# A change to a kernel

A Trainium2 kernel in raw Bass for eight cores. Each change is traced through the code before it is run; then its result is given, and at the end why.

## The inputs

From the reference program:

~~~python
kernel_name = 'mk_prb_d1_jaxref_4096_321ca8'
def setup_inputs(seed: int = 0):
    np.random.seed(seed)
    _w = jnp.asarray
    def _L0_attn_setup():
        import jax, jax.numpy as jnp
        import numpy as np
        H = 4096
        NH = 32
        QR = 1536
        KVR = 512
        RD = 64
        ND = 128
        VD = 128
        QK = RD + ND
        EPS = 1e-06
        THETA = 10000.0
        B, S = (2, 1024)
        def rmsnorm(x, w):
            norm = jnp.sqrt(jnp.sum(x * x, axis=-1, keepdims=True)) * x.shape[-1] ** (-0.5)
            return x / (norm + EPS) * w
        def rope_cos_sin(seq_len):
            inv_freq = 1.0 / THETA ** (jnp.arange(0, RD, 2, dtype=jnp.float32) / RD)
            t = jnp.arange(seq_len, dtype=jnp.float32)
            freqs = jnp.outer(t, inv_freq)
            emb = jnp.concatenate([freqs, freqs], -1)
            return (jnp.cos(emb), jnpp_cos_sin_dummy() if False else jnp.sin(emb))
        def rotate_half(x):
            x1, x2 = jnp.split(x, 2, axis=-1)
            return jnp.concatenate([-x2, x1], axis=-1)
        key = jax.random.key(seed)
        ks = jax.random.split(key, 8)
        sc = 0.02
        return {'hidden_states': jax.random.normal(ks[0], (B, S, H), jnp.float32), 'w_qa': jax.random.normal(ks[1], (H, QR), jnp.float32) * sc, 'g_qa': jnp.ones((QR,), jnp.float32), 'w_qb': jax.random.normal(ks[2], (QR, NH * QK), jnp.float32) * sc, 'w_kva': jax.random.normal(ks[3], (H, KVR + RD), jnp.float32) * sc, 'g_kva': jnp.ones((KVR,), jnp.float32), 'w_kvb': jax.random.normal(ks[4], (KVR, NH * (ND + VD)), jnp.float32) * sc, 'w_o': jax.random.normal(ks[5], (NH * VD, H), jnp.float32) * sc}
    _L0_attn_in = _L0_attn_setup()
    def _L0_ffn_setup():
        import jax, jax.numpy as jnp
        import numpy as np
        OUT, IN, RANK = (4096, 4096, 1024)
        B, T = (4, 4096)
        key = jax.random.key(seed)
        kx, ku, ks, kv = jax.random.split(key, 4)
        x = jax.random.normal(kx, (B, T, IN), dtype=jnp.float32)
        U = jax.random.normal(ku, (OUT, RANK), dtype=jnp.float32) / np.sqrt(OUT)
        S = jax.random.uniform(ks, (RANK,), dtype=jnp.float32, minval=0.1, maxval=10.0)
        S = jnp.sort(S)[::-1]
        V = jax.random.normal(kv, (IN, RANK), dtype=jnp.float32) / np.sqrt(IN)
        return {'x': x, 'U': U, 'S': S, 'V': V}
    _L0_ffn_in = _L0_ffn_setup()
    _d = {
        "L0_attn_hidden_states": _L0_attn_in["hidden_states"],
        "L0_attn_w_qa": _L0_attn_in["w_qa"],
        "L0_attn_g_qa": _L0_attn_in["g_qa"],
        "L0_attn_w_qb": _L0_attn_in["w_qb"],
        "L0_attn_w_kva": _L0_attn_in["w_kva"],
        "L0_attn_g_kva": _L0_attn_in["g_kva"],
        "L0_attn_w_kvb": _L0_attn_in["w_kvb"],
        "L0_attn_w_o": _L0_attn_in["w_o"],
        "L0_ffn_U": _L0_ffn_in["U"],
        "L0_ffn_S": _L0_ffn_in["S"],
        "L0_ffn_V": _L0_ffn_in["V"],
    }
    _x0 = _d["L0_attn_hidden_states"]
    _d["L0_attn_hidden_states"] = jax.random.normal(jax.random.fold_in(jax.random.key(seed), 1), (2, 4096, 4096), dtype=_x0.dtype)
    del _x0
    return _d
~~~

## The kernel

This version passes the check below. Parts that the changes do not touch are left out, as marked.

~~~python
import math
import numpy as np
from contextlib import ExitStack
import concourse.bass as bass
import concourse.mybir as mybir
from concourse.bass_utils import run_bass_kernel_spmd
F32 = mybir.dt.float32
BF16 = mybir.dt.bfloat16
AF = mybir.ActivationFunctionType
ALU = mybir.AluOpType
AX = mybir.AxisListType
D, QR, KVR, NH, RANK = 4096, 1536, 512, 32, 1024
TO, TB = 1024, 4096
RD, ND, VD = 64, 128, 128
DC, QRC, KVC, RC = D // 128, QR // 128, KVR // 128, RANK // 128
TSB, TSO, NQC, KS, NJ = TB // 128, TO // 128, TO // 512, TB // 128, D // 512
KVW, HW, KW = KVR + RD, ND + RD, ND + VD
EPS_LN, EPS_RMS = 1e-5, 1e-6
SCALE = (ND + RD) ** (-0.5)
NW = QRC + RC
NB, BT = TB // 256, 256
NSLOT = 5
KVH = 290
KVP = 2 * KVH
T0 = TSB - TSO
def build_program():
    nc = bass.Bass("TRN2", target_bir_lowering=False)
    def din(name, shape):
        return nc.dram_tensor(name, list(shape), F32, kind="ExternalInput").ap()
    xb = din("xb", (NB, 128, DC * BT))
    x = din("x", (TO, D))
    wcols = din("wcols", (NW, 128, DC * 128))
    g_qa = din("g_qa", (QR,))
    w_qb = din("w_qb", (QR, NH * HW))
    w_kva = din("w_kva", (128, DC * KVW))
    g_kva = din("g_kva", (KVR,))
    w_kvb = din("w_kvb", (KVR, NH * KW))
    w_o = din("w_o", (NJ, 128, NH * 512))
    uT_in = din("uT", (NJ, 128, RC * 512))
    Sv = din("Sv", (RANK,))
    tabs = din("tabs", (NB, 128, 256))
    ident = din("ident", (128, 128))
    perm2 = din("perm2", (128, 128))
# ... lines 44 to 46 left out
    out = nc.dram_tensor("out", [TO, D], F32, kind="ExternalOutput").ap()
    oT_st = nc.dram_tensor("oT_st", [NH, 128, TO], BF16, kind="Internal").ap()
    with ExitStack() as top:
        E = top.enter_context
        def sem(name):
            return E(nc.semaphore(name))
        def at(name, shape, dt, kb):
            return nc.alloc_sbuf_tensor_at(name, shape, dt, offset=16512 + int(kb * 1024))
# ... lines 55 to 67 left out
        NCONST = len(const_vals) + 6
        k_cnT = at("k_cnT", [128, KVC * TB], BF16, 2.53125)
# ... lines 70 to 87 left out
        X = at("X", [128, NSLOT * DC * BT], BF16, 90.53125)
        tab = at("tab", [128, NB * 256], BF16, 170.53125)
        wcol = [at(f"wcol{i}", [128, DC * 128], BF16, (178.53125, 186.53125, 154.53125, 162.53125)[i])
                for i in range(4)]
        mrB = at("mrB", [128, 2 * TO], F32, 194.53125)
        g_kvaB = at("g_kvaB", [128, KVR], F32, 202.53125)
        cwB = at("cwB", [128, KVP], F32, 204.53125)
        knopeT = [at("knopeT0", [128, TB], BF16, 154.53125), at("knopeT1", [128, TB], BF16, 90.53125)]
        V1h = [at("V1h0", [128, TB], BF16, 162.53125), at("V1h1", [128, TB], BF16, 98.53125)]
        PT = [at(f"PT{i}", [128, 1024], BF16, 106.53125 + 2 * i) for i in range(4)]
        qnopeT = [at(f"qnopeT{i}", [128, TO], BF16, 114.53125 + 2 * i) for i in range(2)]
        qropeM = [at(f"qropeM{i}", [65, TO], BF16, 118.53125 + 2 * i) for i in range(2)]
        qr = at("qr", [128, TO], BF16, 122.53125)
        qcos = at("qcos", [128, TO], BF16, 124.53125)
        qsin = at("qsin", [128, TO], BF16, 126.53125)
# ... lines 103 to 108 left out
        lnl = at("lnl", [128, 512], F32, 147.53125)
        rl = at("rl", [128, 512], F32, 149.53125)
        kdiag = at("kdiag", [128, 128], BF16, 151.53125)
        kmax = at("kmax", [128, 1], F32, 151.78125)
        wqn = [at(f"wqn{i}", [128, QRC * ND], BF16, 170.53125 + 8 * i) for i in range(2)]
        wqr = [at(f"wqr{i}", [128, QRC * 128], BF16, 173.53125 + 8 * i) for i in range(2)]
        wkvb = [at(f"wkvb{i}", [128, KVC * KW], BF16, 176.53125 + 8 * i) for i in range(2)]
        oTs = [at(f"oTs{i}", [128, TO], BF16, 194.53125 + 2 * i) for i in range(2)]
        oTq = at("oTq", [128, 12 * TO], BF16, 46.53125)
        oTk = at("oTk", [128, 16 * TO], BF16, 2.53125)
        oTc = at("oTc", [128, 2 * TO], BF16, 34.53125)
        wo_buf = [at("wo0", [128, NH * 512], BF16, 154.53125), at("wo1", [128, NH * 512], BF16, 90.53125)]
        uT = [at("uT0", [128, RC * 512], BF16, 186.53125), at("uT1", [128, RC * 512], BF16, 122.53125)]
        xres = [at(f"xres{i}", [128, 512], F32, 130.53125 + 2 * i) for i in range(2)]
        stage = [at(f"stage{i}", [128, 512], F32, 134.53125 + 2 * i) for i in range(2)]
        s_ps = [E(nc.psum_tensor(f"sps{i}", [128, 1024], F32)) for i in range(2)]
        av_ps = [E(nc.psum_tensor(f"avps{i}", [128, 512], F32)) for i in range(2)]
        f_ps = [E(nc.psum_tensor(f"fps{i}", [128, 512], F32)) for i in range(2)]
# ... lines 127 to 140 left out
        d_cq = sem("d_cq")
        t_q, s_sq, v_raw, t_ssq = sem("t_q"), sem("s_sq"), sem("v_raw"), sem("t_ssq")
        s_rt, v_ra, v_re, v_ri, v_rB = sem("s_rt"), sem("v_ra"), sem("v_re"), sem("v_ri"), sem("v_rB")
        t_h, v_h = sem("t_h"), sem("v_h")
        d_wqn = [sem(f"d_wqn{i}") for i in range(2)]
        d_wqr = [sem(f"d_wqr{i}") for i in range(2)]
        d_wkv = [sem(f"d_wkv{i}") for i in range(2)]
        t_k, s_k, s_ksq, t_ks = sem("t_k"), sem("s_k"), sem("s_ksq"), sem("t_ks")
        v_kx, v_kd, t_kb, v_kg = sem("v_kx"), sem("v_kd"), sem("t_kb"), sem("v_kg")
        t_qn, v_qn, s_qsn = sem("t_qn"), sem("v_qn"), sem("s_qsn")
        t_qr, v_qr, s_qsr, v_qc = sem("t_qr"), sem("v_qr"), sem("s_qsr"), sem("v_qc")
        t_pm, v_pm, v_rot = sem("t_pm"), sem("v_pm"), sem("v_rot")
        d_qra, d_qrb = sem("d_qra"), sem("d_qrb")
        t_qq, v_row = sem("t_qq"), sem("v_row")
        t_v, s_v = sem("t_v"), sem("s_v")
        t_s, s_exp, t_av, v_add = sem("t_s"), sem("s_exp"), sem("t_av"), sem("v_add")
# ... lines 157 to 160 left out
        d_wo0 = [sem(f"d_wo0_{i}") for i in range(4)]
        d_u = [sem(f"d_u{i}") for i in range(2)]
        d_xr = [sem(f"d_xr{i}") for i in range(2)]
        d_out = [sem(f"d_out{i}") for i in range(2)]
        t_out, v_out = sem("t_out"), sem("v_out")
        NST = 32
        def adds_done(g):
            return 15 * (g // 16) + max(g % 16, 1)
        def pairs(t):
            return t // 2 + 1
        QUNITS = [(0, 0), (1, 0), (2, 0), (0, 1), (1, 1), (2, 1)]
        QUNITS += [(c, hf) for c in range(3, QRC) for hf in range(NQC)]
        NQU = len(QUNITS)
        def chunk_done(e, i):
            if i < QRC:
                e.wait_ge(t_q, QUNITS.index((i, 1)) + 1)
            else:
                e.wait_ge(t_h, 2 * (i - QRC) + 2)
        def xslot(b):
            return (3 + b) % NSLOT
        def block_landed(e, b):
            e.wait_ge(d_x[xslot(b)], 32 * math.ceil(b / NSLOT))
        Xv = X[:].rearrange("p (s c n) -> p s c n", s=NSLOT, c=DC)
        def heads_stored(e, n):
            e.wait_ge(d_os[0], 16 * (n // 2))
            e.wait_ge(d_os[1], 16 * (n // 2))
        def store(e, n):
            j, tc, pb = n // TSO, n % TSO, n % 2
            e.wait_ge(v_out, n + 1)
            e.dma_start(out=out[tc * 128:(tc + 1) * 128, j * 512:(j + 1) * 512], in_=stage[pb][:]
                        ).then_inc(d_out[pb], 16)
        def sync_program(e):
            e.dma_start(out=ident_f32[:], in_=ident[:, :]).then_inc(d_c32, 16)
            e.dma_start(out=g_kvaB[:], in_=g_kva[None, :].broadcast_to((128, KVR))).then_inc(d_c32, 16)
            e.dma_start(out=g_qaT[:], in_=g_qa.rearrange("(c p) -> p c", p=128),
                        allow_slow_non_contiguous=True).then_inc(d_c32, 16)
            e.dma_start(out=SvT[:], in_=Sv.rearrange("(c p) -> p c", p=128),
                        allow_slow_non_contiguous=True).then_inc(d_c32, 16)
            for h in range(-1, NH):
                t = h + 1
                if h >= 1 and h % 2 == 0:
                    e.wait_ge(t_s, h * NST)
                    e.dma_start(out=qropeM[1][0:64, :], in_=qrot[64:128, :]).then_inc(d_qrb, 16)
                if h == 0:
# ... lines 205 to 208 left out
                if t < NH and t % 2 == 0:
                    e.wait_ge(v_rot, pairs(t))
                    if h >= 1:
                        e.wait_ge(t_s, h * NST)
                    e.dma_start(out=qropeM[0][0:64, :], in_=qrot[0:64, :]).then_inc(d_qra, 16)
                if h == NH - 2:
                    e.wait_ge(t_qn, NH * 2)
                    for k in range(3):
                        heads_stored(e, 4 * k + 4)
                        e.dma_start(out=oTq[:, 4 * k * TO:(4 * k + 4) * TO].rearrange("p (c n) -> p c n", c=4),
                                    in_=oT_st[4 * k:4 * k + 4, :, :].rearrange("c p n -> p c n")).then_inc(d_ot[k], 16)
            e.wait_ge(t_v, NH * 8)
            for k in range(3, 7):
                heads_stored(e, 4 * k + 4)
                e.dma_start(out=oTk[:, (4 * k - 12) * TO:(4 * k - 8) * TO].rearrange("p (c n) -> p c n", c=4),
                            in_=oT_st[4 * k:4 * k + 4, :, :].rearrange("c p n -> p c n")).then_inc(d_ot[k], 16)
            e.wait_ge(v_rot, NH // 2)
            heads_stored(e, 30)
# ... lines 227 to 242 left out
        def gpsimd_program(e):
# ... lines 244 to 260 left out
                    e.wait_ge(t_kv, 2 * (b - NSLOT) + 2)
                e.dma_start(out=Xv[:, s, :, :], in_=xb[b, :, :].rearrange("p (c n) -> p c n", c=DC)
                            ).then_inc(d_x[s], 16)
                e.dma_start(out=tab[:, b * 256:b * 256 + 256], in_=tabs[b, :, :]).then_inc(d_x[s], 16)
            def attention_weights(t):
                wb = t % 2
                e.dma_start(out=wkvb[wb][:].rearrange("p (c m) -> p c m", c=KVC),
                            in_=w_kvb[:, t * KW:(t + 1) * KW].rearrange("(c p) m -> p c m", p=128)
                            ).then_inc(d_wkv[wb], 16)
                e.dma_start(out=wqn[wb][:].rearrange("p (c m) -> p c m", c=QRC),
                            in_=w_qb[:, t * HW:t * HW + ND].rearrange("(c p) m -> p c m", p=128)
                            ).then_inc(d_wqn[wb], 16)
            def rotary_weights(k):
                for v in range(2):
                    e.dma_start(out=wqr[k % 2][:].rearrange("p (c m) -> p c m", c=QRC)[:, :, v * 64:v * 64 + 64],
                                in_=w_qb[:, (2 * k + v) * HW + ND:(2 * k + v) * HW + HW].rearrange("(c p) m -> p c m", p=128)
                                ).then_inc(d_wqr[k % 2], 16)
            for i in range(NW):
                if i == 2:
                    e.wait_ge(t_kv, 24)
                if i >= 4:
                    chunk_done(e, i - 4)
                e.dma_start(out=wcol[i % 4][:], in_=wcols[i, :, :]).then_inc(d_wcol[i % 4], 16)
                if i == 8:
                    e.wait_ge(v_kro, TSB)
                    attention_weights(0)
                    rotary_weights(0)
                if i == 18:
                    e.wait_ge(t_ssq, NQU)
                    e.dma_start(out=cosQ[:], in_=cosq[:, :]).then_inc(d_cq, 16)
                    e.dma_start(out=sinQ[:], in_=sinq[:, :]).then_inc(d_cq, 16)
            for t in range(1, NH):
                if t == 1:
                    chunk_done(e, 16)
                else:
                    e.wait_ge(t_v, (t - 1) * 8)
                attention_weights(t)
                if t % 2 == 0:
                    k = t // 2
                    if k >= 2:
                        e.wait_ge(t_qr, (k - 1) * 2)
                    rotary_weights(k)
            e.dma_start(out=uT[0][:], in_=uT_in[0, :, :]).then_inc(d_u[0], 16)
            e.wait_ge(t_v, NH * 8)
            e.wait_ge(t_av, (NH - 1) * NST)
            for k in range(4):
                c = slice(8 * k * 512, (8 * k + 8) * 512)
                e.dma_start(out=wo_buf[0][:, c], in_=w_o[0, :, c]).then_inc(d_wo0[k], 16)
            for j in range(1, NJ):
                wb = j % 2
                if j == 1:
                    e.wait_ge(t_av, NH * NST)
                    e.wait_ge(v_ls, 2 * NH)
                else:
                    e.wait_ge(t_out, (j - 1) * TSO)
                e.dma_start(out=wo_buf[wb][:], in_=w_o[j, :, :]).then_inc(d_wo[wb], 16)
                e.dma_start(out=uT[wb][:], in_=uT_in[j, :, :]).then_inc(d_u[wb], 16)
        def vector_program(e):
            e.memset(ropeP[64:65, :], 1.0).then_inc(v_const, 1)
# ... lines 320 to 327 left out
            def chain(it):
                S = 16 * (it % 2)
# ... lines 330 to 384 left out
            def centre(k, part):
                e.wait_ge(s_krp, T0 + 2 * k + 2)
                c = slice(part * DC // 2, (part + 1) * DC // 2)
                e.tensor_tensor(Xv[:, k, c, :], Xv[:, k, c, :],
                                mrB[:, k * BT:(k + 1) * BT][:, None, :].broadcast_to((128, DC // 2, BT)),
                                ALU.add).then_inc(v_cen, 1)
# ... lines 391 to 423 left out
            def rms(hf):
                c = slice(hf * 512, hf * 512 + 512)
                dev = mrB[:, TO + hf * 512:TO + hf * 512 + 512]
                e.wait_ge(s_rt, hf + 1)
                e.tensor_tensor(rstdB[:, c], rstdB[:, c], dev, ALU.mult).then_inc(v_ra, 1)
                e.wait_ge(v_ra, hf + 1)
                e.tensor_scalar(rstdB[:, c], rstdB[:, c], EPS_RMS, None, ALU.add).then_inc(v_re, 1)
                e.wait_ge(v_re, hf + 1)
                e.reciprocal(rstdB[:, c], rstdB[:, c]).then_inc(v_ri, 1)
                e.wait_ge(v_ri, hf + 1)
                e.tensor_tensor(rstdB[:, c], rstdB[:, c], dev, ALU.mult).then_inc(v_rB, 1)
# ... lines 435 to 459 left out
            def head_out(f):
                h, qc = f // 2, f % 2
                e.wait_ge(s_rl, f + 1)
                e.wait_ge(t_av, (f + 1) * 16)
                if qc == 0 and h >= 2:
                    e.wait_ge(d_os[h % 2], 16 * (h // 2))
                e.tensor_tensor(oTs[h % 2][:, qc * 512:qc * 512 + 512], av_ps[qc][:], rl[:], ALU.mult
                                ).then_inc(v_o, 1)
            for h in range(-1, NH):
                t = h + 1
                for i in range(NST):
# ... lines 471 to 474 left out
                    if t < NH:
# ... lines 476 to 502 left out
                        if t % 2 == 0:
# ... lines 504 to 508 left out
                            if i == 22 or i == 24:
                                n = (i - 22) // 2
                                c = slice(n * 512, n * 512 + 512)
                                e.wait_ge(t_pm, t + n + 1)
                                e.tensor_tensor(qsin[:, c], av_ps[0][:], sinQ[:, c], ALU.mult).then_inc(v_pm, 1)
                            if i == 25:
                                e.wait_ge(v_pm, t + 2)
# ... lines 516 to 520 left out
                        if i == 26 or i == 28:
# ... lines 522 to 524 left out
                            if n == 0 and h >= 1:
                                e.wait_ge(t_s, h * NST)
                            e.tensor_scalar(qropeM[t % 2][64:65, n * 512:n * 512 + 512], av_ps[0][64:65, :], -0.5,
                                            grow[64:65, 10:11], ALU.mult, ALU.add).then_inc(v_row, 1)
# ... lines 529 to 539 left out
        def scalar_program(e):
            e.wait_ge(v_const, NCONST)
            def keys_out(it):
                t = (it + 8) % TSB
                e.wait_ge(t_kcn, it + 1)
                e.activation(k_cnT[:].rearrange("p (c n) -> p c n", c=KVC)[:, :, t * 128:(t + 1) * 128],
                             kcn_ps[:].rearrange("p (c n) -> p c n", c=KVC), AF.Identity).then_inc(s_kct, 1)
                e.wait_ge(t_krp, it + 1)
                i = e.activation(ropeP[0:64, t * 128:(t + 1) * 128], krp_ps[0:64, 0:128], AF.Identity)
                if it >= T0:
                    i = e.activation(mrB[:].rearrange("p (b n) -> p b n", b=2)[:, :, t * 128:(t + 1) * 128],
                                     krp_ps[:, 128:384].rearrange("p (b n) -> p b n", b=2), AF.Identity)
                i.then_inc(s_krp, 1)
            for it in range(TSB):
                S = 16 * (it % 2)
# ... lines 555 to 573 left out
            def recip(f):
                e.wait_ge(t_l, f + 1)
                if f >= 1:
                    e.wait_ge(s_rl, f)
                e.activation(lnl[:], f_ps[f % 2 == 0][:], AF.Ln).then_inc(s_ln, 1)
                e.wait_ge(s_ln, f + 1)
                if f >= 1:
                    e.wait_ge(v_o, f)
                e.activation(rl[:], lnl[:], AF.Exp, scale=-1.0).then_inc(s_rl, 1)
            for h in range(-1, NH):
                t = h + 1
                for i in range(NST):
                    if i == 0 and 0 <= h:
                        e.wait_ge(t_v, h * 8 + 8)
                        e.activation(V1h[h % 2][:, 7 * 512:], f_ps[1][:], AF.Identity).then_inc(s_v, 1)
                    if i == 2 and h >= 1:
                        recip(2 * h - 1)
                    if i == 18 and h >= 0:
                        recip(2 * h)
                    if t < NH:
                        if 1 <= i <= 8:
                            n = i - 1
                            e.wait_ge(t_k, t * 8 + n + 1)
                            if n == 0 and h >= 1:
                                e.wait_ge(t_s, h * NST)
                            e.activation(knopeT[t % 2][:, n * 512:(n + 1) * 512], f_ps[n % 2][:], AF.Identity
                                         ).then_inc(s_k, 1)
# ... lines 601 to 607 left out
                        if i == 13:
                            e.wait_ge(v_qn, t * 2 + 2)
                            if t >= 1:
                                e.wait_ge(t_qq, t * 2)
                            e.activation(qsqn[:], qnopeT[t % 2][:], AF.Square).then_inc(s_qsn, 1)
                        if i == 17 and t % 2 == 0:
                            e.wait_ge(v_qr, t + 2)
                            if t >= 2:
                                e.wait_ge(t_qq, t * 2)
                            e.activation(qsqr[:], qr[:], AF.Square).then_inc(s_qsr, 1)
                        if i >= 18 and i % 2 == 0:
                            n = (i - 18) // 2
                            e.wait_ge(t_v, t * 8 + n + 1)
                            if n == 0 and h >= 1:
                                e.wait_ge(t_av, h * NST)
                            e.activation(V1h[t % 2][:, n * 512:(n + 1) * 512], f_ps[n % 2][:], AF.Identity
                                         ).then_inc(s_v, 1)
                    if h >= 0:
                        g = h * NST + i
                        e.wait_ge(t_s, g + 1)
                        if g >= 4:
                            e.wait_ge(t_av, g - 3)
                            e.wait_ge(v_add, adds_done(g - 4))
                        e.activation(PT[g % 4][:], s_ps[g % 2][:], AF.Exp, scale=SCALE).then_inc(s_exp, 1)
            recip(2 * NH - 1)
        def tensor_program(e):
            e.wait_ge(v_const, NCONST)
            def project(it, c):
                b, i2 = it // 2, it % 2
                xs = Xv[:, xslot(b), c, i2 * 128:i2 * 128 + 128]
                w = c * KVP
                first, last = c == 0, c == DC - 1
                e.matmul(kv_ps[i2][:, 0:KVH], xs, w_kva_bf[:, w:w + KVH], start=first, stop=last)
                e.matmul(kv_ps[i2][:, 512:512 + KVH], xs, w_kva_bf[:, w + KVH:w + KVP], start=first, stop=last)
                return e.matmul(gr_ps[i2][:, 0:128], xs, xs, start=first, stop=last)
# ... lines 643 to 687 left out
            def unit(n, w, hf):
                for c in range(DC):
                    if n == 0 and c == 8:
                        to_keys(TSB - 2)
                    i = e.matmul(qu_ps[n % 2][:], w[:, c * 128:(c + 1) * 128], Xv[:, 2 * hf:2 * hf + 2, c, :],
                                 start=(c == 0), stop=(c == DC - 1), skip_group_check=True)
                return i
            def squares(n):
                qrc, hf = QUNITS[n]
                e.wait_ge(s_sq, n + 1)
                e.matmul(ssq_ps[:, hf * 512:hf * 512 + 512], ones_bf[:], qsq[n % 2][:], start=(qrc == 0),
                         stop=(qrc == QRC - 1), skip_group_check=True).then_inc(t_ssq, 1)
            for n, (qrc, hf) in enumerate(QUNITS):
                e.wait_ge(d_wcol[qrc % 4], 16 * (qrc // 4 + 1))
# ... lines 702 to 715 left out
                if n == 6:
                    e.wait_ge(v_kda, 1)
                    e.wait_ge(s_krp, TSB)
                    e.matmul(krp_ps[:, 128:256], ones_bf[:], kd_a[:], start=True, stop=True,
                             skip_group_check=True).then_inc(t_kr2, 1)
            for n in range(RC * NQC):
                rc, hf = n // NQC, n % NQC
# ... lines 723 to 735 left out
            def scores(g):
                h, qc, p = g // NST, g // 16 % 2, g % 16
                q = slice(qc * 512, qc * 512 + 512)
                if g % NST == 0:
                    e.wait_ge(s_k, h * 8 + 8)
                    e.wait_ge(v_qn, h * 2 + 2)
                    e.wait_ge(v_row, h * 2 + 2)
                    if h % 2 == 0:
# ... lines 744 to 751 left out
                    e.matmul(o, knopeT[h % 2][:, k:k + 128], qnopeT[h % 2][:, q], start=True, stop=False)
                    i = e.matmul(o, ropeP[:, k:k + 128], qropeM[h % 2][:, q], start=False, stop=True)
                i.then_inc(t_s, 1)
            def av(g):
                h, qc, p = g // NST, g // 16 % 2, g % 16
                e.wait_ge(s_exp, g + 1)
                if qc == 0 and p % 2 == 0:
                    e.wait_ge(s_v, h * 8 + p // 2 + 1)
                if p == 0 and g >= NST:
                    e.wait_ge(v_o, g // 16 - 1)
                if p == 0 and qc == 0:
                    e.wait_ge(v_row, h * 2 + 2)
                if p == 0 and qc == 1 and h + 1 < NH:
                    e.wait_ge(v_kg, 2 * (h + 1) + 1)
                for u in range(2):
                    k = (2 * p + u) * 128
                    i = e.matmul(av_ps[qc][:], V1h[h % 2][:, k:k + 128], PT[g % 4][:, u * 512:u * 512 + 512],
                                 start=(p == 0 and u == 0), stop=(p == 15 and u == 1), skip_group_check=True)
                i.then_inc(t_av, 1)
            def sum_rows(f):
                e.wait_ge(v_ls, f + 1)
                e.matmul(f_ps[f % 2 == 0][:], ones_bf[:], lsum[:], start=True, stop=True).then_inc(t_l, 1)
            for h in range(-1, NH):
                t = h + 1
                w = t % 2
                for i in range(NST):
                    if h >= 0:
                        scores(h * NST + i)
                    if t < NH:
                        if i < 8:
                            if i == 0:
                                e.wait_ge(d_wkv[w], 16 * (t // 2 + 1))
                                if h >= 0:
                                    e.wait_ge(s_v, t * 8 - 1)
                                else:
                                    e.wait_ge(v_h, RC * NQC - 1)
                            elif i == 1:
                                if h >= 0:
                                    e.wait_ge(s_v, t * 8)
                                else:
                                    e.wait_ge(v_h, RC * NQC)
                            else:
                                e.wait_ge(s_k, t * 8 + i - 1)
                                if i == 2 and h >= 1:
                                    e.wait_ge(s_ln, 2 * h)
                            for c in range(KVC):
                                m = e.matmul(f_ps[i % 2][:], wkvb[w][:, c * KW:c * KW + ND],
                                             k_cnT[:, c * TB + i * 512:c * TB + i * 512 + 512],
                                             start=(c == 0), stop=(c == KVC - 1))
                            m.then_inc(t_k, 1)
                        elif i < 12:
                            n, half = (i - 8) // 2, i % 2
                            if i == 8:
# ... lines 805 to 811 left out
                            if half == 1:
                                m.then_inc(t_qn, 1)
                        elif i < 16:
                            n, half = (i - 12) // 2, i % 2
                            if t % 2 == 0:
                                if i == 12:
                                    e.wait_ge(d_wqr[t // 2 % 2], 32 * (t // 4 + 1))
                                if half == 0:
                                    e.wait_ge(v_qn, t * 2 + n + 1)
                                for c in range(6 * half, 6 * half + 6):
                                    m = e.matmul(f_ps[n][:], wqr[t // 2 % 2][:, c * 128:c * 128 + 128],
                                                 q_cnT[:, c * TO + n * 512:c * TO + n * 512 + 512],
                                                 start=(c == 0), stop=(c == QRC - 1))
                                if half == 1:
                                    m.then_inc(t_qr, 1)
                        else:
                            n, half = (i - 16) // 2, i % 2
                            if half == 0:
                                if n < 2:
                                    e.wait_ge(v_qn, t * 2 + n + 1)
                                    if t % 2 == 0:
                                        e.wait_ge(v_qr, t + n + 1)
                                    if n == 1 and h >= 0:
                                        e.wait_ge(s_ln, 2 * h + 1)
                                else:
                                    e.wait_ge(s_v, t * 8 + n - 1)
                            for slot in (2 * half, 2 * half + 1):
                                ts = n * 4 + slot
                                for c in range(KVC):
                                    m = e.matmul(f_ps[n % 2][:, slot * 128:(slot + 1) * 128],
                                                 k_cnT[:, c * TB + ts * 128:c * TB + ts * 128 + 128],
                                                 wkvb[w][:, c * KW + ND:c * KW + KW],
                                                 start=(slot == 0 and c == 0), stop=(slot == 3 and c == KVC - 1),
                                                 skip_group_check=True)
                            if half == 1:
                                m.then_inc(t_v, 1)
                        if 6 <= i <= 13:
                            n = i - 6
                            e.wait_ge(s_ksq, t * 4 + n // 2 + 1)
                            if n == 0 and h >= 1:
                                e.wait_ge(v_o, 2 * h)
                            for k in range(4):
# ... lines 854 to 858 left out
                        if i == 15:
                            e.wait_ge(v_kd, t + 1)
                            e.matmul(av_ps[1][:, 128:256], ones_bf[:], kdiag[:], start=True, stop=True,
                                     skip_group_check=True).then_inc(t_kb, 1)
                        if t % 2 == 0 and (i == 20 or i == 22):
                            n = (i - 20) // 2
                            e.wait_ge(v_qr, t + n + 1)
                            if n == 0 and h >= 0:
                                e.wait_ge(v_o, 2 * h + 1)
                            if n == 1:
                                e.wait_ge(v_pm, t + 1)
                            e.matmul(av_ps[0][:], perm2_bf[:], qr[:, n * 512:n * 512 + 512], start=True, stop=True,
                                     skip_group_check=True).then_inc(t_pm, 1)
                        if i == 25 or i == 27:
                            n = (i - 25) // 2
# ... lines 874 to 885 left out
                            e.matmul(av_ps[0][:], sel_bf[:, w * 128:w * 128 + 128], qsqr[:, c], start=False,
                                     stop=True, skip_group_check=True).then_inc(t_qq, 1)
                    if h >= 0:
                        if i == 1 and h >= 1:
                            e.wait_ge(s_k, min(t, NH - 1) * 8 + (1 if t < NH else 8))
                            sum_rows(2 * h - 1)
                        if i == 17:
                            if t < NH and t % 2 == 0:
                                e.wait_ge(v_qr, t + 2)
                            sum_rows(2 * h)
                        if h * NST + i >= 1:
                            av(h * NST + i - 1)
            def head_tokens(c, tc):
                src, k = (oTq, c) if c < 12 else (oTk, c - 12) if c < 28 else (oTc, c - 28) if c < 30 else (oTs[c - 30], 0)
                return src[:, k * TO + tc * 128:k * TO + tc * 128 + 128]
# ... lines 901 to 916 left out
            def ffn_part(n):
                j, tc = n // TSO, n % TSO
                if tc == 0:
                    e.wait_ge(d_u[j % 2], 16 * (j // 2 + 1))
                for rc in range(RC):
                    i = e.matmul(out_ps[n % 4], h1sT[:, rc * TO + tc * 128:rc * TO + tc * 128 + 128],
                                 uT[j % 2][:, rc * 512:(rc + 1) * 512], start=False, stop=(rc == RC - 1))
                return i
            e.wait_ge(s_exp, NH * NST - 1)
            heads_part(0, 0, 16)
            av(NH * NST - 1)
# ... lines 928 to 930 left out
            for n in range(1, NJ * TSO):
                j = n // TSO
                if n == 2:
                    e.wait_ge(s_exp, NH * NST)
                if n >= 4:
                    e.wait_ge(v_out, n - 3)
# ... lines 937 to 947 left out
def make_tables():
    t = np.arange(TB, dtype=np.float64)
    inv = 1.0 / (10000.0 ** (np.arange(0, RD, 2, dtype=np.float64) / RD))
    freqs = np.outer(t, inv)
    emb = np.concatenate([freqs, freqs], axis=-1)
    return np.cos(emb).astype(np.float32), np.sin(emb).astype(np.float32)
def make_consts():
    ident = np.eye(128, dtype=np.float32)
    perm2 = np.zeros((128, 128), dtype=np.float32)
    for o in (0, 64):
        for i in range(32):
            perm2[o + i + 32, o + i] = -1.0
            perm2[o + i, o + i + 32] = 1.0
    sel = np.zeros((128, 256), dtype=np.float32)
    sel[0:64, 0:128] = 1.0
    sel[64:128, 128:256] = 1.0
    return ident, perm2, sel
def make_in_map(weights, x_full, r):
# ... lines 966 to 973 left out
    m.update(xb=np.ascontiguousarray(xo).reshape(NB, 128, DC * BT),
             x=np.ascontiguousarray(x_full[own]),
             tabs=np.ascontiguousarray(tab.reshape(NB, 2, 128, 128).transpose(0, 2, 1, 3)).reshape(NB, 128, 256),
             cosq=np.tile(cos[own].T, (2, 1)), sinq=np.tile(sin[own].T, (2, 1)),
             ident=ident, perm2=perm2, sel=sel)
    return m
def by_partition(w):
    return np.ascontiguousarray(w.reshape(-1, 128, w.shape[1]).transpose(1, 0, 2)).reshape(128, -1)
def column_blocks(w):
    return np.stack([by_partition(w[:, j * 512:(j + 1) * 512]) for j in range(NJ)])
def kernel(L0_attn_hidden_states, L0_attn_w_qa, L0_attn_g_qa, L0_attn_w_qb,
           L0_attn_w_kva, L0_attn_g_kva, L0_attn_w_kvb, L0_attn_w_o,
           L0_ffn_U, L0_ffn_S, L0_ffn_V):
    nc = build_program()
    cols = np.concatenate([np.asarray(L0_attn_w_qa, dtype=np.float32),
                           np.asarray(L0_ffn_V, dtype=np.float32)], axis=1)
    weights = {
        "wcols": np.stack([by_partition(cols[:, i * 128:(i + 1) * 128]) for i in range(NW)]),
        "g_qa": np.ascontiguousarray(L0_attn_g_qa, dtype=np.float32),
        "w_qb": np.ascontiguousarray(L0_attn_w_qb, dtype=np.float32),
        "w_kva": by_partition(np.asarray(L0_attn_w_kva, dtype=np.float32)),
        "g_kva": np.ascontiguousarray(L0_attn_g_kva, dtype=np.float32),
        "w_kvb": np.ascontiguousarray(L0_attn_w_kvb, dtype=np.float32),
        "w_o": column_blocks(np.asarray(L0_attn_w_o, dtype=np.float32)),
        "uT": column_blocks(np.asarray(L0_ffn_U, dtype=np.float32).T),
        "Sv": np.ascontiguousarray(L0_ffn_S, dtype=np.float32),
    }
    x = np.asarray(L0_attn_hidden_states, dtype=np.float32)
    in_maps = []
    for core in range(8):
# ... lines 1004 to 1007 left out
    for core in range(8):
# ... lines 1009 to 1012 left out
~~~

## The check

Each version is built for the chip and then run in the instruction-level simulator with its race detector on. The run must end, and the outputs must be finite and agree with the reference within bounds. A version can fail by a data race, a semaphore race, a deadlock, NaN or inf, wrong values, a read of memory that it has not written, or a refusal by the build. The simulator fills memory that was never written with NaN and refuses most reads of bytes that still belong to an earlier tile. The race detector takes semaphore waits and drains, with what follows from them, as order. Queue order serves between TensorE's matmuls and transposes, except in the row-tile case below; on another engine it does not order a compute instruction's write after an earlier compute instruction's read, whatever the distance. It also counts as data races, when nothing orders them, two engines on one PSUM bank and 32-partition quadrant, reads included; two matmuls from different row tiles of one tiling mode into one bank and quadrant; and two Pool instructions in which different Q7 cores both read or both write the same 16 partitions, the cores being counted from each operand's start partition. A wait on an engine's compute instruction covers its earlier compute instructions. Most reads of SBUF or PSUM bytes last written under another tensor's name are refused, padding included.

## Change 1, to the kernel above

~~~diff
--- before.py
+++ after.py
@@ -34,7 +34,8 @@
     w_qb = din("w_qb", (QR, NH * HW))
     w_kva = din("w_kva", (128, DC * KVW))
     g_kva = din("g_kva", (KVR,))
-    w_kvb = din("w_kvb", (KVR, NH * KW))
+    wk_in = din("wk", (NH, 128, KVC * ND))
+    wv_in = din("wv", (NH // 2, 128, KVC * 2 * VD))
     w_o = din("w_o", (NJ, 128, NH * 512))
     uT_in = din("uT", (NJ, 128, RC * 512))
     Sv = din("Sv", (RANK,))
@@ -92,8 +93,8 @@
         mrB = at("mrB", [128, 2 * TO], F32, 194.53125)
         g_kvaB = at("g_kvaB", [128, KVR], F32, 202.53125)
         cwB = at("cwB", [128, KVP], F32, 204.53125)
-        knopeT = [at("knopeT0", [128, TB], BF16, 154.53125), at("knopeT1", [128, TB], BF16, 90.53125)]
-        V1h = [at("V1h0", [128, TB], BF16, 162.53125), at("V1h1", [128, TB], BF16, 98.53125)]
+        knopeT = [at("knopeT0", [128, TB], BF16, 186.53125), at("knopeT1", [128, TB], BF16, 198.53125)]
+        Vp = [at("Vp0", [128, 2 * TB], BF16, 154.53125), at("Vp1", [128, 2 * TB], BF16, 90.53125)]
         PT = [at(f"PT{i}", [128, 1024], BF16, 106.53125 + 2 * i) for i in range(4)]
         qnopeT = [at(f"qnopeT{i}", [128, TO], BF16, 114.53125 + 2 * i) for i in range(2)]
         qropeM = [at(f"qropeM{i}", [65, TO], BF16, 118.53125 + 2 * i) for i in range(2)]
@@ -112,7 +113,8 @@
         kmax = at("kmax", [128, 1], F32, 151.78125)
         wqn = [at(f"wqn{i}", [128, QRC * ND], BF16, 170.53125 + 8 * i) for i in range(2)]
         wqr = [at(f"wqr{i}", [128, QRC * 128], BF16, 173.53125 + 8 * i) for i in range(2)]
-        wkvb = [at(f"wkvb{i}", [128, KVC * KW], BF16, 176.53125 + 8 * i) for i in range(2)]
+        wv = [at(f"wv{i}", [128, KVC * 2 * VD], BF16, 176.53125 + 8 * i) for i in range(2)]
+        wk = [at("wk0", [128, KVC * ND], BF16, 206.53125), at("wk1", [128, KVC * ND], BF16, 152.53125)]
         oTs = [at(f"oTs{i}", [128, TO], BF16, 194.53125 + 2 * i) for i in range(2)]
         oTq = at("oTq", [128, 12 * TO], BF16, 46.53125)
         oTk = at("oTk", [128, 16 * TO], BF16, 2.53125)
@@ -144,7 +146,8 @@
         t_h, v_h = sem("t_h"), sem("v_h")
         d_wqn = [sem(f"d_wqn{i}") for i in range(2)]
         d_wqr = [sem(f"d_wqr{i}") for i in range(2)]
-        d_wkv = [sem(f"d_wkv{i}") for i in range(2)]
+        d_wk2 = [sem(f"d_wk2_{i}") for i in range(2)]
+        d_wv = [sem(f"d_wv{i}") for i in range(2)]
         t_k, s_k, s_ksq, t_ks = sem("t_k"), sem("s_k"), sem("s_ksq"), sem("t_ks")
         v_kx, v_kd, t_kb, v_kg = sem("v_kx"), sem("v_kd"), sem("t_kb"), sem("v_kg")
         t_qn, v_qn, s_qsn = sem("t_qn"), sem("v_qn"), sem("s_qsn")
@@ -164,6 +167,8 @@
         d_out = [sem(f"d_out{i}") for i in range(2)]
         t_out, v_out = sem("t_out"), sem("v_out")
         NST = 32
+        def values_before(h):
+            return min(16 + 8 * h, 16 * (NH // 2))
         def adds_done(g):
             return 15 * (g // 16) + max(g % 16, 1)
         def pairs(t):
@@ -217,6 +222,7 @@
                         heads_stored(e, 4 * k + 4)
                         e.dma_start(out=oTq[:, 4 * k * TO:(4 * k + 4) * TO].rearrange("p (c n) -> p c n", c=4),
                                     in_=oT_st[4 * k:4 * k + 4, :, :].rearrange("c p n -> p c n")).then_inc(d_ot[k], 16)
+            e.wait_ge(t_k, NH * 8)
             e.wait_ge(t_v, NH * 8)
             for k in range(3, 7):
                 heads_stored(e, 4 * k + 4)
@@ -264,9 +270,7 @@
                 e.dma_start(out=tab[:, b * 256:b * 256 + 256], in_=tabs[b, :, :]).then_inc(d_x[s], 16)
             def attention_weights(t):
                 wb = t % 2
-                e.dma_start(out=wkvb[wb][:].rearrange("p (c m) -> p c m", c=KVC),
-                            in_=w_kvb[:, t * KW:(t + 1) * KW].rearrange("(c p) m -> p c m", p=128)
-                            ).then_inc(d_wkv[wb], 16)
+                e.dma_start(out=wk[wb][:], in_=wk_in[t, :, :]).then_inc(d_wk2[wb], 16)
                 e.dma_start(out=wqn[wb][:].rearrange("p (c m) -> p c m", c=QRC),
                             in_=w_qb[:, t * HW:t * HW + ND].rearrange("(c p) m -> p c m", p=128)
                             ).then_inc(d_wqn[wb], 16)
@@ -275,6 +279,8 @@
                     e.dma_start(out=wqr[k % 2][:].rearrange("p (c m) -> p c m", c=QRC)[:, :, v * 64:v * 64 + 64],
                                 in_=w_qb[:, (2 * k + v) * HW + ND:(2 * k + v) * HW + HW].rearrange("(c p) m -> p c m", p=128)
                                 ).then_inc(d_wqr[k % 2], 16)
+            def value_weights(p):
+                e.dma_start(out=wv[p % 2][:], in_=wv_in[p, :, :]).then_inc(d_wv[p % 2], 16)
             for i in range(NW):
                 if i == 2:
                     e.wait_ge(t_kv, 24)
@@ -285,24 +291,30 @@
                     e.wait_ge(v_kro, TSB)
                     attention_weights(0)
                     rotary_weights(0)
+                    value_weights(0)
                 if i == 18:
                     e.wait_ge(t_ssq, NQU)
                     e.dma_start(out=cosQ[:], in_=cosq[:, :]).then_inc(d_cq, 16)
                     e.dma_start(out=sinQ[:], in_=sinq[:, :]).then_inc(d_cq, 16)
             for t in range(1, NH):
                 if t == 1:
-                    chunk_done(e, 16)
+                    chunk_done(e, NW - 1)
                 else:
-                    e.wait_ge(t_v, (t - 1) * 8)
+                    e.wait_ge(t_qn, (t - 1) * 2)
                 attention_weights(t)
+                if t % 2 == 1 and t < NH - 1:
+                    p = (t + 1) // 2
+                    if p >= 2:
+                        e.wait_ge(t_v, 16 * (p - 1))
+                    value_weights(p)
                 if t % 2 == 0:
                     k = t // 2
                     if k >= 2:
                         e.wait_ge(t_qr, (k - 1) * 2)
                     rotary_weights(k)
+            e.wait_ge(t_qn, NH * 2)
+            e.wait_ge(t_av, (NH - 1) * NST)
             e.dma_start(out=uT[0][:], in_=uT_in[0, :, :]).then_inc(d_u[0], 16)
-            e.wait_ge(t_v, NH * 8)
-            e.wait_ge(t_av, (NH - 1) * NST)
             for k in range(4):
                 c = slice(8 * k * 512, (8 * k + 8) * 512)
                 e.dma_start(out=wo_buf[0][:, c], in_=w_o[0, :, c]).then_inc(d_wo0[k], 16)
@@ -580,12 +592,17 @@
                 if f >= 1:
                     e.wait_ge(v_o, f)
                 e.activation(rl[:], lnl[:], AF.Exp, scale=-1.0).then_inc(s_rl, 1)
+            def values_out(m):
+                p, n = m // 16, m % 16
+                e.wait_ge(t_v, m + 1)
+                e.activation(Vp[p % 2][:].rearrange("p (u k n) -> p k u n", u=2, k=KS)[:, 2 * n:2 * n + 2, :, :],
+                             f_ps[m % 2][:].rearrange("p (k u n) -> p k u n", k=2, u=2), AF.Identity
+                             ).then_inc(s_v, 1)
             for h in range(-1, NH):
                 t = h + 1
                 for i in range(NST):
-                    if i == 0 and 0 <= h:
-                        e.wait_ge(t_v, h * 8 + 8)
-                        e.activation(V1h[h % 2][:, 7 * 512:], f_ps[1][:], AF.Identity).then_inc(s_v, 1)
+                    if i == 0 and 0 <= h < NH - 1:
+                        values_out(values_before(h) - 1)
                     if i == 2 and h >= 1:
                         recip(2 * h - 1)
                     if i == 18 and h >= 0:
@@ -615,13 +632,12 @@
                             if t >= 2:
                                 e.wait_ge(t_qq, t * 2)
                             e.activation(qsqr[:], qr[:], AF.Square).then_inc(s_qsr, 1)
-                        if i >= 18 and i % 2 == 0:
-                            n = (i - 18) // 2
-                            e.wait_ge(t_v, t * 8 + n + 1)
-                            if n == 0 and h >= 1:
+                        if h < 0 and i >= 17:
+                            values_out(i - 17)
+                        if 0 <= h < NH - 2 and i >= 18 and i % 2 == 0:
+                            if i == 18 and h >= 2 and h % 2 == 0:
                                 e.wait_ge(t_av, h * NST)
-                            e.activation(V1h[t % 2][:, n * 512:(n + 1) * 512], f_ps[n % 2][:], AF.Identity
-                                         ).then_inc(s_v, 1)
+                            values_out(values_before(h) + (i - 18) // 2)
                     if h >= 0:
                         g = h * NST + i
                         e.wait_ge(t_s, g + 1)
@@ -755,8 +771,10 @@
             def av(g):
                 h, qc, p = g // NST, g // 16 % 2, g % 16
                 e.wait_ge(s_exp, g + 1)
-                if qc == 0 and p % 2 == 0:
-                    e.wait_ge(s_v, h * 8 + p // 2 + 1)
+                if qc == 0 and h % 2 == 0 and p == 0:
+                    e.wait_ge(s_v, h * 8 + 15)
+                if qc == 0 and h % 2 == 0 and p == 15:
+                    e.wait_ge(s_v, h * 8 + 16)
                 if p == 0 and g >= NST:
                     e.wait_ge(v_o, g // 16 - 1)
                 if p == 0 and qc == 0:
@@ -765,12 +783,21 @@
                     e.wait_ge(v_kg, 2 * (h + 1) + 1)
                 for u in range(2):
                     k = (2 * p + u) * 128
-                    i = e.matmul(av_ps[qc][:], V1h[h % 2][:, k:k + 128], PT[g % 4][:, u * 512:u * 512 + 512],
+                    i = e.matmul(av_ps[qc][:], Vp[h // 2 % 2][:, h % 2 * TB + k:h % 2 * TB + k + 128], PT[g % 4][:, u * 512:u * 512 + 512],
                                  start=(p == 0 and u == 0), stop=(p == 15 and u == 1), skip_group_check=True)
                 i.then_inc(t_av, 1)
             def sum_rows(f):
                 e.wait_ge(v_ls, f + 1)
                 e.matmul(f_ps[f % 2 == 0][:], ones_bf[:], lsum[:], start=True, stop=True).then_inc(t_l, 1)
+            def values(m, half):
+                ts = 2 * (m % 16) + half
+                for c in range(KVC):
+                    i = e.matmul(f_ps[m % 2][:, half * 256:half * 256 + 256],
+                                 k_cnT[:, c * TB + ts * 128:c * TB + ts * 128 + 128],
+                                 wv[m // 16 % 2][:, c * 2 * VD:(c + 1) * 2 * VD],
+                                 start=(half == 0 and c == 0), stop=(half == 1 and c == KVC - 1),
+                                 skip_group_check=True)
+                return i
             for h in range(-1, NH):
                 t = h + 1
                 w = t % 2
@@ -780,14 +807,14 @@
                     if t < NH:
                         if i < 8:
                             if i == 0:
-                                e.wait_ge(d_wkv[w], 16 * (t // 2 + 1))
+                                e.wait_ge(d_wk2[w], 16 * (t // 2 + 1))
                                 if h >= 0:
-                                    e.wait_ge(s_v, t * 8 - 1)
+                                    e.wait_ge(s_v, values_before(h) - 1)
                                 else:
                                     e.wait_ge(v_h, RC * NQC - 1)
                             elif i == 1:
                                 if h >= 0:
-                                    e.wait_ge(s_v, t * 8)
+                                    e.wait_ge(s_v, values_before(h))
                                 else:
                                     e.wait_ge(v_h, RC * NQC)
                             else:
@@ -795,7 +822,7 @@
                                 if i == 2 and h >= 1:
                                     e.wait_ge(s_ln, 2 * h)
                             for c in range(KVC):
-                                m = e.matmul(f_ps[i % 2][:], wkvb[w][:, c * KW:c * KW + ND],
+                                m = e.matmul(f_ps[i % 2][:], wk[w][:, c * ND:c * ND + ND],
                                              k_cnT[:, c * TB + i * 512:c * TB + i * 512 + 512],
                                              start=(c == 0), stop=(c == KVC - 1))
                             m.then_inc(t_k, 1)
@@ -824,27 +851,34 @@
                                                  start=(c == 0), stop=(c == QRC - 1))
                                 if half == 1:
                                     m.then_inc(t_qr, 1)
-                        else:
+                        elif h < 0:
+                            m = i - 16
+                            if m == 0:
+                                e.wait_ge(d_wv[0], 16)
+                            if m < 2:
+                                e.wait_ge(v_qn, m + 1)
+                                e.wait_ge(v_qr, m + 1)
+                            else:
+                                e.wait_ge(s_v, m - 1)
+                            values(m, 0)
+                            values(m, 1).then_inc(t_v, 1)
+                        elif h < NH - 2:
                             n, half = (i - 16) // 2, i % 2
+                            m = values_before(h) + n
                             if half == 0:
+                                if i == 16:
+                                    e.wait_ge(d_wv[m // 16 % 2], 16 * (m // 32 + 1))
                                 if n < 2:
                                     e.wait_ge(v_qn, t * 2 + n + 1)
                                     if t % 2 == 0:
                                         e.wait_ge(v_qr, t + n + 1)
-                                    if n == 1 and h >= 0:
+                                    if n == 1:
                                         e.wait_ge(s_ln, 2 * h + 1)
                                 else:
-                                    e.wait_ge(s_v, t * 8 + n - 1)
-                            for slot in (2 * half, 2 * half + 1):
-                                ts = n * 4 + slot
-                                for c in range(KVC):
-                                    m = e.matmul(f_ps[n % 2][:, slot * 128:(slot + 1) * 128],
-                                                 k_cnT[:, c * TB + ts * 128:c * TB + ts * 128 + 128],
-                                                 wkvb[w][:, c * KW + ND:c * KW + KW],
-                                                 start=(slot == 0 and c == 0), stop=(slot == 3 and c == KVC - 1),
-                                                 skip_group_check=True)
+                                    e.wait_ge(s_v, m - 1)
+                            v = values(m, half)
                             if half == 1:
-                                m.then_inc(t_v, 1)
+                                v.then_inc(t_v, 1)
                         if 6 <= i <= 13:
                             n = i - 6
                             e.wait_ge(s_ksq, t * 4 + n // 2 + 1)
@@ -987,13 +1021,15 @@
     nc = build_program()
     cols = np.concatenate([np.asarray(L0_attn_w_qa, dtype=np.float32),
                            np.asarray(L0_ffn_V, dtype=np.float32)], axis=1)
+    kvb = np.asarray(L0_attn_w_kvb, dtype=np.float32).reshape(KVR, NH, KW)
     weights = {
         "wcols": np.stack([by_partition(cols[:, i * 128:(i + 1) * 128]) for i in range(NW)]),
         "g_qa": np.ascontiguousarray(L0_attn_g_qa, dtype=np.float32),
         "w_qb": np.ascontiguousarray(L0_attn_w_qb, dtype=np.float32),
         "w_kva": by_partition(np.asarray(L0_attn_w_kva, dtype=np.float32)),
         "g_kva": np.ascontiguousarray(L0_attn_g_kva, dtype=np.float32),
-        "w_kvb": np.ascontiguousarray(L0_attn_w_kvb, dtype=np.float32),
+        "wk": np.stack([by_partition(kvb[:, t, 0:ND]) for t in range(NH)]),
+        "wv": np.stack([by_partition(kvb[:, 2 * p:2 * p + 2, ND:].reshape(KVR, 2 * VD)) for p in range(NH // 2)]),
         "w_o": column_blocks(np.asarray(L0_attn_w_o, dtype=np.float32)),
         "uT": column_blocks(np.asarray(L0_ffn_U, dtype=np.float32).T),
         "Sv": np.ascontiguousarray(L0_ffn_S, dtype=np.float32),
~~~

### Trace

**Step 1. Hunks in order.**
- DRAM: `w_kvb` becomes `wk` (NH,128,512) and `wv` (16,128,1024).
- SBUF: `knopeT` moves to 186.53 and 198.53. `V1h` becomes `Vp` (16 KiB each, one pair of heads) at 154.53 and 90.53.
- SBUF: `wkvb` becomes `wv` at 176.53/184.53 and `wk` at 206.53 and 152.53.
- Semaphores: `d_wkv` becomes `d_wk2` and `d_wv`. `values_before` is new.
- Sync: adds `t_k` >= 256 before the `oTk` loads.
- Pool: new loads and waits; the `uT[0]` load moves behind `t_qn` 64 and `t_av` 992.
- Scalar: `values_out` evacuates `f_ps` to `Vp`.
- Tensor: `values` uses 256-wide output; `av` and the `f_ps` waits are changed.
- Host: weights repacked.

**Step 2. Space.** `wk0` takes 4*128*2 = 1024 bytes. It ends at 16512 + 207.53125*1024 = 229024, below 224 KiB = 229376. `wk1` spans 152.53 to 153.53, above `kmax`, which ends just past 151.78. `wv` takes 2 KiB, exactly the old `wkvb` size, ending at 178.53 and 186.53. Lines 70 to 87 and 103 to 108 are left out, so buffers placed there cannot be compared.

**Step 3. Does `wk0` hit `cwB`?** `cwB` holds 580*4 = 2320 bytes, 204.53 to about 206.80, so its tail (float 512 onward) lies under `wk0`. The load follows `e.wait_ge(v_kro, TSB)`. The `chain` body is partly left out. Those tail columns lie in the rotary part of the 576-wide key projection, whose end `v_kro` appears to count. No printed line shows a later read.

**Step 4. Does `wk1` hit X slot 3?** X slots are 16 KiB; slot 3 is 138.53 to 154.53, read by `unit` with hf=1. The first write is at t=1 behind `chunk_done(e, NW - 1)`: `t_h` >= 2*7+2 = 16, all 16 second-phase units. The old wait for chunk 16 would not have covered this; the new one does. Nothing before it needs `wk1`, so no cycle arises.

**Step 5. `knopeT` regions.** `knopeT0` lies on `wcol1` (chunk 17 last). Its first write waits `t_k` 1, a matmul issued after every unit; the Trainium skill's page "TensorE: Matmul & The Clock Gate" says matmuls complete in program order. `knopeT1` covers the upper half of `mrB` (read as `dev` in `rms`), `g_kvaB` and most of `cwB`. It is first written at t=1 after `t_k` 9, while the tensor engine already waited `v_h` 16, behind the vector reads. `oTs` ends at 198.53 and only touches its edge. Reuse waits `t_s` >= h*32, which covers head h-1, the previous user.

**Step 6. Does `uT0` arrive too early over `knopeT0`?** The last user is head 30. `t_av` >= 992 means av(991), after all of head 30's scores. The load also feeds `d_u[0]` once, then j=2 and so on, matching 16*(j//2+1).

**Step 7. `wo_buf[0]`, 154.53 to 186.53, without the `t_v` wait.** It covers `Vp0` (pair 14, heads 28 and 29), both `wqn`, `wqr` and `wv`. The last `values` matmul is m=255 at h=29, ahead of av(991) in the queue. `wqn[1]` is last read for t=31, which `t_qn` 64 covers. `wqr` is last read at t=30. All closed. `wo_buf[1]` covers `Vp1` and waits `t_av` 1024.

**Step 8. `k_cnT` under `oTk`.** Values now finish at h=29, keys at h=30 i=7. The added `e.wait_ge(t_k, NH * 8)` covers the later one. `oTc` at 34.53 is now reachable earlier; its owner is in left-out lines, with `v_rot` 16 and 30 stored heads still awaited.

**Step 9. Pool loads.** `wk`/`wqn` for t wait `t_qn` 2(t-1), so t-2 has finished i=11. `wv` for pair p is loaded at t=2p-1 after `t_v` 16(p-1), the end of pair p-2. p=15 is issued at t=29. The consumer waits 16*(m//32+1): m=16 gives 16 on `d_wv[1]`, m=32 gives 32 on `d_wv[0]`, m=240 gives 128 on `d_wv[1]`. Two fills of one `d_wv` semaphore are never in flight together. Pair p is needed at h=2p-2, whereas its gates open at h=2p-4 or before, so there is no cycle.

**Step 10. Counting values.** h=-1 makes m 0..15; scalar takes 0..14 at i=17..31 and 15 at h=0 i=0. h=0 makes 16..23, h=29 makes 248..255, and 255 is evacuated at h=30 i=0 because values_before(30)=256. Scalar total is 256. h=31 takes none.

**Step 11. `Vp` reuse and reads.** Pair p is written from h=2p-2, i=18; `t_av` >= h*32 releases pair p-2. For odd h the same pair continues. Even h, p=0 waits `s_v` 8h+15, which is tiles 0..29; p=15 waits 8h+16, tiles 30 and 31. Odd heads read what the queue already awaited. At h=30 the need is 256, available.

**Step 12. `f_ps` banks.** At i=0, `s_v` >= values_before(h)-1 frees the even bank, and i=1 the odd. For m>=2 at h=-1, and for n>=2 at later h, the wait is m-1, the evacuation of m-2. At h=-1, m<2 waits `v_qn` and `v_qr` m+1. `start` at half 0, c=0 clears the bank's bits; half 1 overwrites its own clear columns, as the skill's PSUM page describes.

**Step 13. Is a lost wait missed at h=30?** The branch that waited `s_ln` 61 is skipped. `sum_rows(62)` writes `f_ps[1]`, read by `recip(60)`. But av(992) waits `v_o` >= 61, and head_out(60) waits `s_rl` 61, after that Ln. For `f_ps[0]`, the i=2 wait `s_ln` 60 remains; at h=31 the query evacuation precedes the awaited `v_ls` on the vector queue. `sum_rows(63)` follows `v_o` 62. Ordered.

**Step 14. Values and layout.** `wv` packs (c, u, n); the product is tokens by (u, n), evacuated as k,u,n to u*4096+k*128+n. `av` reads `h % 2 * TB + k`. Both activation patterns have three free dims at most and match in shape. `wk` gives 128 columns per c, as read. F32 to BF16 casts stay on Pool. `make_in_map` is partly hidden; its handling of keys is unseen.

**Step 15. Forecast.** No printed line yields a fault. The riskiest new access is `wk1` in X slot 3, closed by `chunk_done(e, NW - 1)`; next is the skipped `s_ln` wait, closed by `e.wait_ge(v_o, g // 16 - 1)`. Residual risk lies in hidden buffers. The version is expected to pass.

Verdict before the run: it passes the check (chance of passing: 83 in 100).

### Result

The version passed the check.

## Why change 1 passed

A near version failed with a data race:

~~~text
RaceCondition: Single-core race (core 0)
READ(X_74) without proper synchronization with prior op WRITE(wk1_117) that updates d_wk2_1 to 16, but this READ only waited on d_wk2_1 >= 0. The prior op is SDMA packets on SWDGE queue 0 (qPoolDynamic) engines 0,1,2,3,4,5,6,7,8,9,10,11,12,13,14,15 (#69 on engine 0).
Prior Instruction I-663 :  PL DMACopy out=[dt.bfloat16@wk1_117_set:[[512, 128], [1, 512]]] in=[dt.float32@wk_set+65536:[[512, 128], [1, 512]]] queue=qPoolDynamic mode=Copy oob_is_err=True cce_op=AluOpType.bypass single_packet=False ant_dge_precooked=False  update:S[d_wk2_1]+=16
[cut]
~~~

From that version to this one:

~~~diff
--- before.py
+++ after.py
@@ -299,5 +299,5 @@
             for t in range(1, NH):
                 if t == 1:
-                    chunk_done(e, 16)
+                    chunk_done(e, NW - 1)
                 else:
                     e.wait_ge(t_qn, (t - 1) * 2)
~~~

The place most easily broken is the first load of `wk[1]`. `wk1` spans 152.53 to 153.53 KiB, inside X slot 3 (138.53 to 154.53). `unit` reads slots 2 and 3 through `Xv[:, 2 * hf:2 * hf + 2, c, :]` when hf is 1, up to the last second-phase unit.

The near version loaded it behind `chunk_done(e, 16)`, which is `t_h` >= 2*(16-12)+2 = 10. Rows 5, 6 and 7 of the second phase could still be reading slot 3. The message names this pair: `READ(X_74)` against `WRITE(wk1_117)`, with the read having waited only on `d_wk2_1 >= 0`. That the read is one of those hf=1 units is likely; the message gives no id for it.

The passing version waits `chunk_done(e, NW - 1)`, `t_h` >= 2*(19-12)+2 = 16, which is all 16 units. In the kernel before the change the buffer was `wkvb1` at 184.53, under `wcol0`, whose last chunk is 16, so the chunk 16 wait was enough there.

The deciding rule comes from the check's text and the message: a DMA write over bytes an engine still reads needs a semaphore wait or an explicit drain, with what follows from them, that covers the last read.

The trace in hindsight. The forecast was right. Step 4 decided it: it placed `wk1` in X slot 3, counted `t_h` 16 and said the chunk 16 wait "would not have covered this", which the near run confirms. Step 13 treats the lost `s_ln` wait; the same skipped branch also held `v_qn` waits, which it touches only through the `v_ls` order. Steps 2, 3, 8, 13 and 14 rest partly on left-out lines (neighbouring buffers, `chain`, the owner of the bytes under `oTc`, the vector queue, `make_in_map`). The pass settles those doubts for the simulator; the chip was not run.

To carry over. When a weight buffer moves onto bytes of another tensor, recompute the wait on its first load from the last reader of the new bytes; a wait sized for the old place can stop short.
